# A change to a kernel

A Trainium2 kernel in raw Bass. Each change is traced through the code before it is run; then its result is given, and at the end why.

## The inputs

The reference program's inputs, by name, type and shape:

~~~text
x: float32 [64, 128, 128]
ctx_1024: float32 [64, 77, 128]
fside_BxSxS2_0: float32 [64, 128, 77]
mask_BxSxS2_ff0: float32 [64, 128, 77]
L0_attn_w_qkv: float32 [384, 128]
L0_attn_w_swiglu: float32 [256, 128]
L0_attn_w_out: float32 [128, 128]
L0_xattn_Wq: float32 [128, 128]
L0_xattn_bq: float32 [128]
L0_xattn_Wk: float32 [128, 128]
L0_xattn_bk: float32 [128]
L0_xattn_Wv: float32 [128, 128]
L0_xattn_bv: float32 [128]
L0_xattn_Wo: float32 [128, 128]
L0_xattn_bo: float32 [128]
L0_ffn_router_w: float32 [8, 128]
L0_ffn_expert_bias: float32 [8]
L0_ffn_w1: float32 [8, 256, 128]
L0_ffn_w3: float32 [8, 256, 128]
L0_ffn_w2: float32 [8, 128, 256]
L0_ffn_sw1: float32 [2, 256, 128]
L0_ffn_sw3: float32 [2, 256, 128]
L0_ffn_sw2: float32 [2, 128, 256]
L1_attn_W_in: float32 [128, 512]
L1_attn_b_in: float32 [512]
L1_attn_conv_w: float32 [256, 1, 4]
L1_attn_conv_b: float32 [256]
L1_attn_x_proj_w: float32 [256, 48]
L1_attn_dt_proj_w: float32 [16, 256]
L1_attn_dt_bias: float32 [256]
L1_attn_A_log: float32 [256, 16]
L1_attn_D_param: float32 [256]
L1_attn_W_out: float32 [256, 128]
L1_attn_b_out: float32 [128]
L1_xattn_Wq: float32 [128, 1024]
L1_xattn_bq: float32 [1024]
L1_xattn_Wk: float32 [128, 1024]
L1_xattn_bk: float32 [1024]
L1_xattn_Wv: float32 [128, 1024]
L1_xattn_bv: float32 [1024]
L1_xattn_Wo: float32 [1024, 128]
L1_xattn_bo: float32 [128]
L1_xattn_ln_gamma: float32 [128]
L1_xattn_ln_beta: float32 [128]
L1_ffn_w_gate: float32 [512, 128]
L1_ffn_w_up: float32 [512, 128]
L1_ffn_w_down: float32 [128, 512]
~~~

## The kernel

This version passes the check below. Parts that the changes do not touch are left out, as marked.

~~~python
from contextlib import ExitStack
import numpy as np
import concourse.bass as bass
from concourse import mybir
F32 = mybir.dt.float32
BF16 = mybir.dt.bfloat16
U32 = mybir.dt.uint32
ALU = mybir.AluOpType
ACT = mybir.ActivationFunctionType
AX = mybir.AxisListType
ds = bass.ds
B, T, D = 64, 128, 128
S2 = 77
GB = 4
NG = B // GB
# ... lines 16 to 28 left out
        self.sem = sem
        self.per_pass = per_pass
    def at(self, done, k):
        return done * self.per_pass + k
# ... lines 33 to 42 left out
    def sb(self, name, shape, dt=F32):
        return self.ctx.enter_context(self.nc.sbuf_tensor(name, shape, dt))
# ... lines 45 to 48 left out
    def lasting(self, name, per_pass):
        return Signal(self.ctx.enter_context(self.nc.semaphore(name)), per_pass)
    def sig(self, name, per_pass=1):
        self.own.append(Signal(self.own_ctx.enter_context(self.nc.semaphore(name)), per_pass))
        return self.own[-1]
# ... lines 54 to 115 left out
        def sb(name, shape, dt=F32):
            return ctx.enter_context(nc.sbuf_tensor(name, shape, dt))
# ... lines 118 to 120 left out
        def sig(name, per_pass=1):
            return core.sig(name, per_pass)
# ... lines 123 to 177 left out
        added = sig("a_added")
        measured = sig("a_measured")
# ... lines 180 to 469 left out
def phase_cross0(core):
# ... lines 471 to 475 left out
    with ExitStack() as ctx:
        def sb(name, shape, dt=F32):
            return ctx.enter_context(nc.sbuf_tensor(name, shape, dt))
        def ps(name, shape, dt=F32):
            return ctx.enter_context(nc.psum_tensor(name, shape, dt))
        core.next_signals()
        def sig(name, per_pass=1):
            return core.sig(name, per_pass)
# ... lines 484 to 503 left out
        y_ps = s_ps[:, quads - 1, 384:512]
        scores = s_ps[:, :, 0:per * S2].rearrange("p r (j s) -> p r j s", s=S2)
        prepared = sig("b_prepared", 2)
# ... lines 507 to 697 left out
        def _(pe):
# ... lines 699 to 734 left out
            def mix(i, s, j):
# ... lines 736 to 740 left out
                for r in range(quads):
                    cols = slice(32 * r, 32 * r + 32)
                    first = 32 * r + (128 - dk) * j
# ... lines 744 to 775 left out
def phase_moe(core):
    nc = core.nc
    with ExitStack() as ctx:
        table = [ctx.enter_context(nc.sbuf_tensor(f"m_table{n}", [128, TILES], U32)) for n in range(2)]
        core.y_dram = nc.dram_tensor("m_y_scratch", [2 * B * T, D], F32, kind="Internal").ap()
        route_and_share(core, table)
        run_experts(core, table, core.y_dram)
def route_and_share(core, table):
# ... lines 784 to 787 left out
    with ExitStack() as ctx:
        def sb(name, shape, dt=F32):
            return ctx.enter_context(nc.sbuf_tensor(name, shape, dt))
        def ps(name, shape, dt=F32):
            return ctx.enter_context(nc.psum_tensor(name, shape, dt))
        core.next_signals()
        def sig(name, per_pass=1):
            return core.sig(name, per_pass)
# ... lines 796 to 899 left out
        def _(act):
            def normalise(g):
# ... lines 902 to 904 left out
                for j in range(GB):
                    i = g * GB + j
                    last = nc.scalar.activation(xs[:, g % slots, 0, j, 0:D], x[:, i, :], ACT.Identity,
                                                bias=shift[:, i:i + 1], scale=core.rstd[:, i:i + 1])
# ... lines 909 to 1143 left out
def run_experts(core, table, y_dram):
    nc = core.nc
    halves = 2
    x_slots, w_slots, y_slots = 5, 3, 5
    with ExitStack() as ctx:
        def sb(name, shape, dt=F32):
            return ctx.enter_context(nc.sbuf_tensor(name, shape, dt))
        def ps(name, shape, dt=F32):
            return ctx.enter_context(nc.psum_tensor(name, shape, dt))
        core.next_signals()
        def sig(name, per_pass=1):
            return core.sig(name, per_pass)
# ... lines 1156 to 1170 left out
        up_ready = sig("e_up_ready", halves)
        silu_ready = sig("e_silu_ready", halves)
# ... lines 1173 to 1178 stand in the diff
            eng.wait_ge(slots[t % len(slots)].sem, slots[t % len(slots)].at(t // len(slots), 16))
        def all_scattered(eng, t):
# ... lines 1181 to 1183 left out
        def _(sp):
            for t in range(TILES):
                first = sp.value_load(table[0][0:1, t:t + 1], min_val=0, max_val=8 * REGION)
# ... lines 1187 to 1201 left out
            sp.wait_ge(core.landed["s"].sem, core.landed["s"].value)
            sp.wait_ge(core.landed["c"].sem, core.landed["c"].value)
# ... lines 1204 to 1216 left out
        def _(act):
            def copy_xT(t):
# ... lines 1219 to 1221 left out
                nc.scalar.activation(xT[:, t % 2, :], turn_ps[:, :], ACT.Copy).then_inc(xT_ready.sem, 1)
# ... lines 1223 to 1228 left out
            for t in range(TILES):
                if t + 1 < TILES:
# ... lines 1231 to 1236 stand in the diff
                landed(dve, x_in, t)
                if t >= y_slots:
# ... lines 1239 to 1252 left out
            for t in range(TILES):
                take_index(t)
                hidden(t, 0)
                if t >= 1:
# ... lines 1257 to 1262 stand in the diff
                landed(pe, x_in, t)
                if t >= 1:
                    pe.wait_ge(xT_ready.sem, xT_ready.at(t - 1, 1))
                for j in range(GB):
                    last = nc.tensor.transpose(turn_ps[:, j * 128:(j + 1) * 128], xg[:, t % x_slots, j, 0:D],
                                               core.ident[:, :])
# ... lines 1269 to 1297 left out
def phase_scan(core):
    nc = core.nc
    x = core.x
    halves, states, rank, taps = 2, 16, 16, 4
    deep = 4
# ... lines 1303 to 1315 left out
    with ExitStack() as ctx:
        def sb(name, shape, dt=F32):
            return ctx.enter_context(nc.sbuf_tensor(name, shape, dt))
        def ps(name, shape, dt=F32):
            return ctx.enter_context(nc.psum_tensor(name, shape, dt))
        core.next_signals()
# ... lines 1322 to 1332 stand in the diff
        conv = sb("s_conv", [128, halves, GB, T])
# ... lines 1334 to 1338 left out
        bc_rows = sb("s_bc_rows", [2 * states, GT])
# ... lines 1340 to 1345 left out
        read = sb("s_read", [128, deep, halves, GT])
        soft = conv_sig
        bc_dram = nc.dram_tensor("s_bc_scratch", [NG, 2 * states, GT], F32, kind="Internal").ap()
        decay = ps("s_decay_ps", [128, halves, GB, T])
        state = ps("s_state_ps", [128, halves, GT])
        y_ps = ps("s_y_ps", [128, halves, GT])
        f_ps = ps("s_f_ps", [128, 2, GT])
# ... lines 1353 to 1359 stand in the diff
        query_taken = sig("s_query_taken", 2)
        offset_ready = sig("s_offset_ready")
        offset_taken = sig("s_offset_taken")
        bias_ready = sig("s_bias_ready")
        bias_taken = sig("s_bias_taken")
# ... lines 1365 to 1369 left out
        combined = sig("s_combined", 3)
# ... lines 1371 to 1378 stand in the diff
        xT_ready = sig("s_xT_ready")
        z_ready = sig("s_z_ready", 4)
        z_copied = sig("s_z_copied", 4)
# ... lines 1382 to 1409 left out
        def ahead(g, n):
            return not isinstance(g, int) or g + n < NG
# ... lines 1412 to 1420 left out
        core.vp_dram = nc.dram_tensor("c_vp_scratch", [B * S2, 16 * 128], F32, kind="Internal").ap()
        lot_in = [sig(f"s_lot_in{n}", 16) for n in range(lot_slots)]
        core.lot_out = [sig(f"s_lot_out{n}", 16) for n in range(stages)]
# ... lines 1424 to 1444 left out
        fold_blocks = 8
        def head_rows(h):
            return slice(64 * (h % 2), 64 * (h % 2 + 1))
        def quad_of(w, k, m):
            return w[:, fold_blocks * m + 4 * k:fold_blocks * m + 4 * k + 4, :].rearrange("p h d -> p (h d)")
        block = ctx.enter_context(nc.Block())
# ... lines 1451 to 1466 stand in the diff
                             ).then_inc(bc_stored.sem, 16)
# ... lines 1468 to 1476 left out
            def load_c(g, c):
                slot = c_in[c % 2]
# ... lines 1479 to 1484 left out
                if c >= 2 or behind(g, 1):
                    sp.wait_ge(slot.sem, slot.at(g, 16 * (c // 2)))
                own = slice(states + per_chunk * c, states + per_chunk * (c + 1))
# ... lines 1488 to 1494 stand in the diff
            load_c(0, 0)
# ... lines 1496 to 1499 left out
            def load_lot(j):
                slot = lot_in[j % lot_slots]
                if j >= lot_slots:
                    sp.wait_ge(lot_made.sem, lot_made.at(parts * (j - lot_slots) + parts - 1, 1))
                    sp.wait_ge(slot.sem, slot.at(j // lot_slots, 0))
                sp.dma_start(lotT[:, j % lot_slots, 0:lot_width(j)],
                             core.ins["ctxT"].rearrange("p a s -> p (a s)")[:, 128 * j:128 * j + lot_width(j)]
                             ).then_inc(slot.sem, 16)
# ... lines 1508 to 1543 left out
        def _(pool):
# ... lines 1545 to 1548 left out
            nc.gpsimd.tensor_tensor(centre[:, :], centre[:, :], core.ident[:, :], ALU.add).then_inc(fold_laid.sem, 1)
# ... lines 1550 to 1555 left out
            nc.gpsimd.memset(xT[:, :, 0:taps - 1], 0.0).then_inc(cleared.sem, 1)
            nc.gpsimd.memset(dtT[:, :], 1.0).then_inc(cleared.sem, 1)
            def add_bo(g, s):
                pool.wait_ge(x_normed.sem, x_normed.at(g, 1))
                nc.gpsimd.tensor_tensor(x[:, ds(g * GB, GB), :], xs[:, :, :],
                                        core.w["s_bo"][:, :].unsqueeze(1).broadcast_to([128, GB, 128]),
# ... lines 1562 to 1572 stand in the diff
                if behind(g, 2):
# ... lines 1574 to 1593 left out
            def drive_state(g, s, n):
# ... lines 1595 to 1603 left out
                elif behind(g, 1):
                    pool.wait_ge(scanned.sem, scanned.at(g - 1, 2 * (states + n - drives + 1)))
# ... lines 1606 to 1608 left out
            def read_aside(g, n):
                k = aside.index(n)
                pool.wait_ge(scanned.sem, scanned.at(g, 2 * n + 2))
                slot = c_in[n // per_chunk % 2]
                pool.wait_ge(slot.sem, slot.at(g, 16 * (n // per_chunk // 2 + 1)))
                home = state_aside[:, (g * len(aside) + k) % 2, :, :]
                nc.gpsimd.tensor_tensor(home, home,
# ... lines 1616 to 1627 stand in the diff
                    if n == 7 and ahead(g, 1):
                        gate_res(g + 1, 1 - s)
                    if n == 12 and ahead(g, 1):
                        make_delta(g + 1, 1 - s)
                    if n == 13 and ahead(g, 1):
# ... lines 1633 to 1650 stand in the diff
                nc.scalar.activation(root[:, own], core.rstd[:, own], ACT.Sqrt).then_inc(rooted.sem, 1)
            def normalise(g, s):
                for n, batch in enumerate(batches):
# ... lines 1654 to 1658 left out
                for j in range(GB):
                    last = nc.scalar.activation(xs[:, j, :], x[:, g * GB + j, :], ACT.Identity,
                                                bias=shift[:, ds(g * GB + j, 1)],
                                                scale=core.rstd[:, ds(g * GB + j, 1)])
                last.then_inc(x_normed.sem, 1)
            def copy_xT(g, s):
                act.wait_ge(x_turned.sem, x_turned.at(g, 1))
                if isinstance(g, int) and g == 0:
# ... lines 1667 to 1669 left out
                nc.scalar.activation(xT[:, :, taps - 1:], f0_ps.rearrange("p (b t) -> p b t", t=T),
# ... lines 1671 to 1682 stand in the diff
                    act.wait_ge(res_ready.sem, res_ready.at(g, 0))
                nc.scalar.activation(res[:, m, :], f_ps[:, m, :], ACT.Identity,
                                     bias=core.w["s_b_in"][:, 2 + m:3 + m]).then_inc(z_copied.sem, 1)
            def tanh_conv(g, s):
                act.wait_ge(conv_fixed.sem, conv_fixed.at(g, 1))
                if behind(g, 1):
                    act.wait_ge(u_ready.sem, u_ready.at(g, 0))
                    act.wait_ge(delta_ready.sem, delta_ready.at(g, 0))
                nc.scalar.activation(conv_sig[:, :, :], conv[:, :, :, :].rearrange("p h b t -> p h (b t)"),
                                     ACT.Tanh, scale=0.5).then_inc(conv_th.sem, 1)
            def open_conv(g, s):
                act.wait_ge(conv_th.sem, conv_th.at(g, 1))
                nc.scalar.activation(conv_sig[:, :, :], conv_sig[:, :, :], ACT.Copy, scale=0.5,
                                     bias=0.5).then_inc(conv_gate.sem, 1)
            def tanh_res(g, s):
                act.wait_ge(z_copied.sem, z_copied.at(g, 4))
# ... lines 1699 to 1701 left out
            def open_res(g, s):
                act.wait_ge(res_th.sem, res_th.at(g, 1))
                nc.scalar.activation(res_gate[:, s, :, :], res_gate[:, s, :, :], ACT.Copy, scale=0.5,
                                     bias=0.5).then_inc(res_open.sem, 1)
            def copy_proj(g, s):
# ... lines 1707 to 1710 left out
                nc.scalar.activation(bc_rows[:, :], f0_ps[rows_bc, :], ACT.Copy).then_inc(proj_copied.sem, 1)
                nc.scalar.activation(dtT[0:rank, :], f0_ps[rows_dt, :], ACT.Copy).then_inc(proj_copied.sem, 1)
# ... lines 1713 to 1722 left out
            def soft_exp(g, s):
                act.wait_ge(raw_taken.sem, raw_taken.at(g, 1))
                nc.scalar.activation(soft[:, :, :], soft[:, :, :], ACT.Exp, scale=-1.0).then_inc(soft_steps.sem, 1)
            def soft_ln(g, s):
                act.wait_ge(soft_steps.sem, soft_steps.at(g, 1))
                nc.scalar.activation(soft[:, :, :], soft[:, :, :], ACT.Ln, bias=1.0).then_inc(soft_steps.sem, 1)
            def decay_state(g, s, n):
# ... lines 1730 to 1736 stand in the diff
                        act.wait_ge(scanned.sem, scanned.at(g, 2 * n - 1 + m))
                    elif behind(g, 1):
                        act.wait_ge(scanned.sem, scanned.at(g - 1, 2 * states - 1 + m))
                    nc.scalar.activation(
                        decay[:, m, :, 1:], delta[:, s, m, :].rearrange("p (b t) -> p b t", t=T)[:, :, 1:],
# ... lines 1742 to 1748 stand in the diff
                        tanh_res(g + 1, 1 - s)
                        open_res(g + 1, 1 - s)
                    if n == 2 and ahead(g, 2):
                        copy_xT(g + 2, s)
                    if n == 4 and ahead(g, 1):
                        copy_proj(g + 1, 1 - s)
                    if n == 6 and ahead(g, 1):
# ... lines 1756 to 1772 left out
            def take_lot(unit):
# ... lines 1774 to 1778 left out
                nc.scalar.activation(stage[0:lot_width(j), unit % stages, :], f_ps[0:lot_width(j), bank_of(unit), :],
                                     ACT.Copy).then_inc(lot_taken.sem, 1)
# ... lines 1781 to 1787 left out
            def take_keys(k):
                act.wait_ge(keys_ready.sem, keys_ready.at(0, k + 1))
                act.wait_ge(bias_ready.sem, bias_ready.at(0, 1))
                for m in range(2):
                    last = nc.scalar.activation(quad_of(wqk, k, m), state[:, m, :], ACT.Copy)
                last.then_inc(keys_taken.sem, 1)
            def take_values(k):
                act.wait_ge(values_ready.sem, values_ready.at(0, k + 1))
                act.wait_ge(offset_ready.sem, offset_ready.at(0, 1))
# ... lines 1797 to 1817 stand in the diff
            tanh_conv(0, 0)
            open_conv(0, 0)
            copy_res(0, 0, 0)
# ... lines 1821 to 1886 stand in the diff
                dve.wait_ge(folded.sem, folded.at(n, 1))
                nc.vector.scalar_tensor_tensor(gap[:, own], gap[:, own], D / 4.0, gap[:, own],
                                               ALU.mult, ALU.mult).then_inc(folded.sem, 1)
                dve.wait_ge(folded.sem, folded.at(n, 2))
                nc.vector.tensor_tensor(rstd, rstd, gap[:, own], ALU.add).then_inc(folded.sem, 1)
                dve.wait_ge(folded.sem, folded.at(n, 3))
                nc.vector.tensor_scalar(rstd, rstd, 1.0 / D, LN_EPS, ALU.mult, ALU.add).then_inc(folded.sem, 1)
                nc.vector.tensor_scalar(mean, mean, 0.5, None, ALU.mult)
            def refine(n):
                own = slice(batches[n].start * GB, batches[n].stop * GB)
                rstd = core.rstd[:, own]
                dve.wait_ge(rooted.sem, rooted.at(n, 1))
                nc.vector.reciprocal(root[:, own], root[:, own]).then_inc(folded.sem, 1)
                dve.wait_ge(folded.sem, folded.at(n, 5))
                nc.vector.tensor_tensor(gap[:, own], rstd, root[:, own], ALU.mult).then_inc(folded.sem, 1)
                dve.wait_ge(folded.sem, folded.at(n, 6))
                nc.vector.scalar_tensor_tensor(gap[:, own], gap[:, own], -0.5, root[:, own],
                                               ALU.mult, ALU.mult).then_inc(folded.sem, 1)
                dve.wait_ge(folded.sem, folded.at(n, 7))
                nc.vector.scalar_tensor_tensor(rstd, gap[:, own], 1.5, root[:, own],
                                               ALU.add, ALU.mult).then_inc(folded.sem, 1)
                dve.wait_ge(folded.sem, folded.at(n, 8))
                nc.vector.scalar_tensor_tensor(shift[:, own], core.mean[:, own], -1.0, rstd,
                                               ALU.mult, ALU.mult).then_inc(folded.sem, 1)
            combine(0)
            fold(0)
            combine(1)
# ... lines 1914 to 1927 stand in the diff
                    dve.wait_ge(keys_taken.sem, keys_taken.at(0, 2))
# ... lines 1929 to 1943 left out
            def read_state(g, s, n):
                dve.wait_ge(scanned.sem, scanned.at(g, 2 * n + 2))
                r = turn_of(g, n)
                if r >= deep:
                    dve.wait_ge(summed.sem, summed.at(0, r - deep + 1))
                if n % per_chunk == 0:
                    c = n // per_chunk
                    slot = c_in[c % 2]
                    dve.wait_ge(slot.sem, slot.at(g, 16 * (c // 2 + 1)))
# ... lines 1953 to 1962 left out
            def leave_group(g, s):
                dve.wait_ge(o_ready.sem, o_ready.at(g, 1))
                dve.wait_ge(bo_added.sem, bo_added.at(g, 1))
                here = x[:, ds(g * GB, GB), :].rearrange("p b d -> p (b d)")
                nc.vector.tensor_tensor(here, f1_ps, here, ALU.add).then_inc(x_steps.sem, 1)
            def body(g, s):
                for n in range(states):
# ... lines 1970 to 1975 stand in the diff
                        leave_group(g - 1, 1 - s)
# ... lines 1977 to 1980 left out
        def _(pe):
# ... lines 1982 to 1985 left out
            def bank_left(g, n, bank):
# ... lines 1987 to 1990 left out
                if bank == 0 and 8 <= n < 11 and ahead(g, 2):
                    pe.wait_ge(z_copied.sem, z_copied.at(g + 2, 1))
                if n >= 11 and ahead(g, 2):
                    pe.wait_ge(z_copied.sem, z_copied.at(g + 2, 3 + bank))
                if g == NG - 1 and bank == 1:
                    pe.wait_ge(x_steps.sem, x_steps.at(g - 1, 1))
            def make_lot(g, unit):
                j, part = unit // parts, unit % parts
                _, n, bank, _, _ = lot_at[unit]
                slot = lot_in[j % lot_slots]
                pe.wait_ge(slot.sem, slot.at(j // lot_slots, 16))
# ... lines 2002 to 2008 left out
            def turn(g, s):
                pe.wait_ge(x_normed.sem, x_normed.at(g, 1))
                lot_gone(g - 2, 0, 0)
                if behind(g, 1):
                    pe.wait_ge(z_copied.sem, z_copied.at(g - 1, 3))
                for j in range(GB):
                    last = nc.tensor.transpose(f0_ps[:, j * 128:(j + 1) * 128], xs[:, j, :], core.ident[:, :])
                last.then_inc(x_turned.sem, 1)
            def project_conv(g, s, m):
# ... lines 2018 to 2025 stand in the diff
                    last = nc.tensor.matmul(f_ps[:, m, :], tap_w[:, k, m * 128:(m + 1) * 128], xT[:, :, k:k + T],
                                            start=(k == 0), stop=(k == taps - 1))
                last.then_inc(z_ready.sem, 1)
            def project_res(g, s, m):
                if m == 0:
                    lot_gone(g - 2, 11, 0)
                pe.wait_ge(z_copied.sem, z_copied.at(g, m + 1))
                nc.tensor.matmul(f_ps[:, m, :], core.w["s_w_in"][:, 256 + m * 128:256 + (m + 1) * 128],
                                 xT[:, :, taps - 1:], start=True, stop=True).then_inc(z_ready.sem, 1)
            def project_bc(g, s):
# ... lines 2036 to 2039 left out
                else:
                    pe.wait_ge(z_copied.sem, z_copied.at(g, 3))
# ... lines 2042 to 2045 left out
            def project_dt(g, s):
# ... lines 2047 to 2051 left out
                if ahead(g, 1):
                    pe.wait_ge(z_copied.sem, z_copied.at(g, 4))
                for m in range(halves):
                    last = nc.tensor.matmul(f_ps[:, m, :], core.w["s_dt_proj"][:, m * 128:(m + 1) * 128],
                                            dtT[:, :], start=True, stop=True)
# ... lines 2057 to 2068 stand in the diff
                pe.wait_ge(read_out.sem, read_out.at(0, r + 1))
                for m in range(halves):
                    last = nc.tensor.matmul(y_ps[:, m, :], core.ident[:, :], read[:, r % deep, m, :],
# ... lines 2072 to 2080 left out
            def project_out(g, s):
                pe.wait_ge(y_ready.sem, y_ready.at(g, 1))
                if ahead(g, 2):
                    pe.wait_ge(z_copied.sem, z_copied.at(g + 2, 4))
# ... lines 2085 to 2134 left out
            def fold_bias():
                pe.wait_ge(query_taken.sem, query_taken.at(0, 2))
                for h in range(2 * fold_blocks):
                    b, rows = h // 2, head_rows(h)
                    last = nc.tensor.matmul(decay[:, h % 2, 1, b:b + 1], wqk[rows, b, :],
                                            core.w["c_bk"][rows, b:b + 1], start=True, stop=True)
                last.then_inc(bias_ready.sem, 1)
            def fold_keys(k):
                pe.wait_ge(query_taken.sem, query_taken.at(0, 2))
                if k >= 1:
                    pe.wait_ge(keys_taken.sem, keys_taken.at(0, k))
                for h in range(8 * k, 8 * k + 8):
                    b, rows = h // 2, head_rows(h)
                    last = nc.tensor.matmul(state[:, h % 2, 128 * (b % 4):128 * (b % 4 + 1)],
                                            wqk[rows, fold_blocks + b, :], wqk[rows, b, :], start=True, stop=True)
                last.then_inc(keys_ready.sem, 1)
            def fold_values(k):
                if k >= 1:
                    pe.wait_ge(values_taken.sem, values_taken.at(0, k))
                for h in range(8 * k, 8 * k + 8):
                    b, rows = h // 2, head_rows(h)
                    last = nc.tensor.matmul(y_ps[:, h % 2, 128 * (b % 4):128 * (b % 4 + 1)],
                                            wvo[rows, b, :], wvo[rows, fold_blocks + b, :], start=True, stop=True)
                last.then_inc(values_ready.sem, 1)
# ... lines 2159 to 2178 stand in the diff
            project_res(1, 1, 1)
            around(pe, body)
            project_out(NG - 1, 1)
def phase_cross1(core):
# ... lines 2183 to 2191 left out
    with ExitStack() as ctx:
        def sb(name, shape, dt=F32):
            return ctx.enter_context(nc.sbuf_tensor(name, shape, dt))
        def ps(name, shape, dt=F32):
            return ctx.enter_context(nc.psum_tensor(name, shape, dt))
        core.next_signals()
        def sig(name, per_pass=1):
            return core.sig(name, per_pass)
# ... lines 2200 to 2220 left out
        y_ps = turn_ps[:, 1, 0:128]
# ... lines 2222 to 2242 left out
        measured = sig("c_measured")
# ... lines 2244 to 2258 left out
        for i in range(-begin, B + 2):
            here = []
# ... lines 2261 to 2270 left out
        def _(sp):
# ... lines 2272 to 2279 left out
            def load_values(i):
# ... lines 2281 to 2283 left out
                slot = vp_in[i % vp_slots]
# ... lines 2285 to 2358 left out
        def _(act):
# ... lines 2360 to 2365 left out
            def take_key(u, n):
# ... lines 2367 to 2371 left out
                nc.scalar.activation(k[:, g % 2, h, :], f_ps[:, mine % 2, 0:GB * S2], ACT.Identity,
                                     bias=core.key_bias[:, h:h + 1]).then_inc(front_taken.sem, 1)
# ... lines 2374 to 2395 left out
            def step(i):
                early, middle, late = plan[i]
# ... lines 2398 to 2410 left out
        def _(dve):
# ... lines 2412 to 2463 left out
            def measure(i):
                dve.wait_ge(summed.sem, summed.at(i, 1))
                nc.vector.bn_stats(core.stats[:, i, :], x[:, i, :]).then_inc(measured.sem, 1)
# ... lines 2467 to 2493 left out
        def _(pe):
# ... lines 2495 to 2539 left out
            def mix(i):
                slot = vp_in[i % vp_slots]
# ... lines 2542 to 2547 left out
            def step(i):
                early, middle, late = plan[i]
# ... lines 2550 to 2562 left out
def phase_quantised(core):
# ... lines 2564 to 2571 left out
    with ExitStack() as ctx:
        def sb(name, shape, dt=F32):
            return ctx.enter_context(nc.sbuf_tensor(name, shape, dt))
        def ps(name, shape, dt=F32):
            return ctx.enter_context(nc.psum_tensor(name, shape, dt))
        core.next_signals()
        def sig(name, per_pass=1):
            return core.sig(name, per_pass)
# ... lines 2580 to 2601 left out
        stats = sb("q_stats", [128, GB, 6])
# ... lines 2603 to 2634 left out
        added = sig("q_added", 2)
# ... lines 2636 to 2772 left out
        def _(dve):
# ... lines 2774 to 2848 left out
            def leave(k, g, s):
# ... lines 2850 to 2852 left out
                for e in range(2):
                    here = x[:, ds(g * GB + 2 * s + e, 1), :].rearrange("p a d -> p (a d)")
# ... lines 2855 to 2937 left out
def build(nc, ins, out):
    with ExitStack() as ctx:
        core = Core(nc, ctx, ins, out)
        core.x = core.sb("x", [128, B, 128])
        core.stats = core.sb("stats", [128, B, 6])
        core.mean = core.sb("mean", [128, B])
        core.rstd = core.sb("rstd", [128, B])
        core.stat_gap = core.sb("stat_gap", [128, B])
        core.stat_root = core.sb("stat_root", [128, B])
        core.stat_turn = core.sb("stat_turn", [128, B])
        core.minus_half = core.sb("minus_half", [128, B])
        core.euler = core.sb("euler", [128, 32])
        core.ln_eps = core.sb("ln_eps", [128, 1])
# ... lines 2951 to 2956 stand in the diff
        core.filled = Landed(ctx.enter_context(nc.semaphore("filled")), FILLS)
        core.x_early = [Landed(ctx.enter_context(nc.semaphore(f"x_early{g}")), 1) for g in range(EARLY)]
        core.w = {}
        core.landed = {phase: Landed(ctx.enter_context(nc.semaphore(f"weights_{phase}")), len(names))
# ... lines 2961 to 2983 left out
        self.sem = sem
        self.value = 16 * count
# ... lines 2986 to 2995 left out
def layout(inputs):
# ... lines 2997 to 3011 left out
    return {
# ... lines 3013 to 3034 left out
        "s_taps": c(np.tile(i["L1_attn_conv_w"].reshape(256, 4).T.reshape(1, 4, 256), (128, 1, 1))),
# ... lines 3036 to 3076 left out
~~~

## The check

Each version is built for the chip and then run in the instruction-level simulator with its race detector on. The run must end, and the outputs must be finite and agree with the reference within bounds. A version can fail by a data race, a semaphore race, a deadlock, NaN or inf, wrong values, a read of memory that it has not written, or a refusal by the build. The simulator fills memory that was never written with NaN and refuses most reads of bytes that still belong to an earlier tile. The race detector takes semaphore waits and drains, with what follows from them, as order. Queue order serves between TensorE's matmuls and transposes, except in the row-tile case below; on another engine it does not order a compute instruction's write after an earlier compute instruction's read, whatever the distance. It also counts as data races, when nothing orders them, two engines on one PSUM bank and 32-partition quadrant, reads included; two matmuls from different row tiles of one tiling mode into one bank and quadrant; and two Pool instructions in which different Q7 cores both read or both write the same 16 partitions, the cores being counted from each operand's start partition. A wait on an engine's compute instruction covers its earlier compute instructions. Most reads of SBUF or PSUM bytes last written under another tensor's name are refused, padding included.

## Change 1, to the kernel above

~~~diff
--- before.py
+++ after.py
@@ -1173,6 +1173,8 @@
         h_ready = sig("e_h_ready", halves)
         downed = sig("e_downed")
         indexed = sig("e_indexed")
+        rates = sig("e_rates")
+        prepared = sig("e_prepared", 3)
         y_ready = sig("e_y_ready")
         scattered = [core.lasting(f"e_scattered{n}", 16 * GB) for n in range(y_slots)]
         def landed(eng, slots, t):
@@ -1231,6 +1233,8 @@
                     copy_xT(t + 1)
                 for n in range(halves):
                     open_gate(t, n)
+            act.wait_ge(core.landed["s"].sem, core.landed["s"].value)
+            nc.scalar.activation(core.decay_rate[:, :, :], core.w["s_A_log"][:, :, :], ACT.Exp).then_inc(rates.sem, 1)
         @block.vector
         def _(dve):
             def take_index(t):
@@ -1257,6 +1261,29 @@
                     weigh(t - 1)
                 hidden(t, 1)
             weigh(TILES - 1)
+            dve.wait_ge(core.landed["s"].sem, core.landed["s"].value)
+            nc.vector.tensor_tensor(
+                core.w["s_taps"][:, :, :], core.w["s_w_in"][:, 0:256].unsqueeze(1).broadcast_to([128, 4, 256]),
+                core.w["s_taps"][:, :, :], ALU.mult)
+            nc.vector.tensor_reduce(core.tap_sum[:, :], core.w["s_conv_w"][:, :, :], AX.X, ALU.add)
+            for t in range(3):
+                last = nc.vector.tensor_reduce(core.early[:, :, t:t + 1], core.w["s_conv_w"][:, :, 0:3 - t],
+                                               AX.X, ALU.add)
+            last.then_inc(prepared.sem, 1)
+            dve.wait_ge(prepared.sem, prepared.at(0, 1))
+            nc.vector.tensor_tensor(core.conv_bias[:, :], core.tap_sum[:, :], core.w["s_b_in"][:, 0:halves], ALU.mult)
+            nc.vector.tensor_tensor(core.early[:, :, :], core.early[:, :, :],
+                                    core.w["s_b_in"][:, 0:halves].unsqueeze(2).broadcast_to(
+                                        [128, halves, 3]), ALU.mult).then_inc(prepared.sem, 1)
+            dve.wait_ge(prepared.sem, prepared.at(0, 2))
+            nc.vector.tensor_tensor(core.conv_bias[:, :], core.conv_bias[:, :], core.w["s_conv_b"][:, :],
+                                    ALU.add)
+            nc.vector.tensor_tensor(core.skip_w[:, :, :], core.ident[:, :].unsqueeze(1).broadcast_to([128, halves, 128]),
+                                    core.w["s_D"][:, :].unsqueeze(2).broadcast_to([128, halves, 128]),
+                                    ALU.mult)
+            dve.wait_ge(rates.sem, rates.at(0, 1))
+            nc.vector.tensor_scalar(core.neg_rate[:, :, :], core.decay_rate[:, :, :], -1.0, None,
+                                    ALU.mult)
         @block.tensor
         def _(pe):
             def turn_x(t):
@@ -1322,11 +1349,6 @@
         def sig(name, per_pass=1):
             return core.sig(name, per_pass)
         tap_w = core.w["s_taps"]
-        decay_rate = sb("s_decay_rate", [128, halves, states])
-        tap_sum = sb("s_tap_sum", [128, halves])
-        conv_bias = sb("s_conv_bias", [128, halves])
-        early = sb("s_early", [128, halves, taps - 1])
-        skip_w = sb("s_skip_w", [128, halves, 128])
         shift = sb("s_shift", [128, B])
         xs = sb("s_xs", [128, GB, 128])
         xT = sb("s_xT", [128, GB, taps - 1 + T])
@@ -1353,7 +1375,10 @@
         f0_ps, f1_ps = f_ps[:, 0, :], f_ps[:, 1, :]
         gap, root = core.stat_gap, core.stat_root
         batches = (range(0, 1), range(1, 3), range(3, NG))
-        y_in = [[sig(f"s_y_in{k}{n}", 16) for n in range(deep)] for k in range(2)]
+        added = (range(3, 6), range(6, 9), range(9, 12), range(12, NG))
+        y_in = [[sig(f"s_y_in{k}{n}", 16) for n in range(3)] for k in range(2)]
+        y_added = [[core.lasting(f"s_y_added{k}{n}", 16) for n in range(len(added))] for k in range(2)]
+        measured = sig("s_measured")
         fold_begun = sig("s_fold_begun", 4)
         fold_laid = sig("s_fold_laid", 4)
         query_centred = sig("s_query_centred", 2)
@@ -1371,8 +1396,6 @@
         folded = sig("s_first_folded", 9)
         rooted = sig("s_first_rooted")
         cleared = sig("s_cleared", 2)
-        rates = sig("s_rates")
-        prepared = sig("s_prepared", 6)
         x_normed = sig("s_x_normed")
         bo_added = sig("s_bo_added")
         x_turned = sig("s_x_turned")
@@ -1451,16 +1474,11 @@
         @block.sync
         def _(sp):
             def load_y(g):
-                if g >= deep:
-                    sp.wait_ge(combined.sem, combined.at(g - deep, 2))
                 for k in range(2):
-                    slot = y_in[k][g % deep]
-                    if g >= deep:
-                        sp.wait_ge(slot.sem, slot.at(g // deep, 0))
                     first = k * B * T + g * GT
-                    sp.dma_start(read[:, g % deep, k, :].rearrange("p (b d) -> p b d", b=GB),
+                    sp.dma_start(read[:, g, k, :].rearrange("p (b d) -> p b d", b=GB),
                                  core.y_dram[first:first + GT, :].rearrange("(b p) d -> p b d", b=GB)
-                                 ).then_inc(slot.sem, 16)
+                                 ).then_inc(y_in[k][g].sem, 16)
             def store_rows(g):
                 sp.wait_ge(proj_copied.sem, proj_copied.at(g, 1))
                 sp.dma_start(bc_dram[ds(g, 1), :, :].rearrange("a n t -> (a n) t"), bc_rows[:, :]
@@ -1488,7 +1506,7 @@
                 sp.dma_start(c_sb[:, c % 2, :, :].rearrange("p n t -> p (n t)"),
                              bc_dram[ds(g, 1), own, :].rearrange("a n t -> a (n t)").broadcast_to(
                                  [128, per_chunk * GT])).then_inc(slot.sem, 16)
-            for g in range(NG):
+            for g in range(added[0].start):
                 load_y(g)
             store_rows(0)
             load_b(0, 0)
@@ -1562,11 +1580,9 @@
                                         ALU.add).then_inc(bo_added.sem, 1)
             def fix_conv(g, s):
                 pool.wait_ge(z_copied.sem, z_copied.at(g, halves))
-                if isinstance(g, int) and g == 0:
-                    pool.wait_ge(prepared.sem, prepared.at(0, 4))
                 first = conv[:, :, :, 0:taps - 1]
                 nc.gpsimd.tensor_tensor(first, first,
-                                        early[:, :, :].unsqueeze(2).broadcast_to([128, halves, GB, taps - 1]),
+                                        core.early[:, :, :].unsqueeze(2).broadcast_to([128, halves, GB, taps - 1]),
                                         ALU.subtract).then_inc(conv_fixed.sem, 1)
             def gate_u(g, s):
                 pool.wait_ge(conv_gate.sem, conv_gate.at(g, 1))
@@ -1616,12 +1632,21 @@
                                         c_sb[:, n // per_chunk % 2, n % per_chunk, :].unsqueeze(1).broadcast_to(
                                             [128, halves, GT]),
                                         ALU.mult).then_inc(aside_read.sem, 1)
+            def add_experts(n, k):
+                if k:
+                    pool.wait_ge(y_added[0][n].sem, y_added[0][n].at(0, 16))
+                first, stop = added[n].start * GB, added[n].stop * GB
+                nc.gpsimd.dma_start(x[:, first:stop, :],
+                                    core.y_dram[k * B * T + first * T:k * B * T + stop * T, :].rearrange(
+                                        "(b p) d -> p b d", p=T), accum_op=ALU.add).then_inc(y_added[k][n].sem, 16)
             def body(g, s):
                 for n in range(states):
                     drive_state(g, s, n)
+                    if g == 0 and n == 0:
+                        fix_conv(1, 1)
                     if n - 2 in aside:
                         read_aside(g, n - 2)
-                    if n == 1 and ahead(g, 1):
+                    if n == (1 if g else 2) and ahead(g, 1):
                         gate_u(g + 1, 1 - s)
                     if n == 3 and ahead(g, 2):
                         add_bo(g + 2, s)
@@ -1633,18 +1658,22 @@
                         mult_du(g + 1, 1 - s)
                     if n == 14 and ahead(g, 2):
                         fix_conv(g + 2, s)
+            for n in range(len(added)):
+                add_experts(n, 0)
             add_bo(0, 0)
+            add_experts(0, 1)
+            add_experts(1, 1)
             fix_conv(0, 0)
             gate_u(0, 0)
             add_bo(1, 1)
             gate_res(0, 0)
+            add_experts(2, 1)
+            add_experts(3, 1)
             make_delta(0, 0)
             mult_du(0, 0)
-            fix_conv(1, 1)
             around(pool, body)
         @block.scalar
         def _(act):
-            nc.scalar.activation(decay_rate[:, :, :], core.w["s_A_log"][:, :, :], ACT.Exp).then_inc(rates.sem, 1)
             def take_root(n):
                 own = slice(batches[n].start * GB, batches[n].stop * GB)
                 act.wait_ge(folded.sem, folded.at(n, 4))
@@ -1671,12 +1700,10 @@
                                      ACT.Copy).then_inc(xT_ready.sem, 1)
             def copy_conv(g, s, m):
                 act.wait_ge(z_ready.sem, z_ready.at(g, m + 1))
-                if isinstance(g, int) and g == 0 and m == 0:
-                    act.wait_ge(prepared.sem, prepared.at(0, 4))
                 if m == 0 and behind(g, 1):
                     act.wait_ge(u_ready.sem, u_ready.at(g, 0))
                 nc.scalar.activation(conv[:, m, :, :].rearrange("p b t -> p (b t)"), f_ps[:, m, :], ACT.Identity,
-                                     bias=conv_bias[:, m:m + 1]).then_inc(z_copied.sem, 1)
+                                     bias=core.conv_bias[:, m:m + 1]).then_inc(z_copied.sem, 1)
             def copy_res(g, s, m):
                 act.wait_ge(z_ready.sem, z_ready.at(g, halves + m + 1))
                 if m == 0 and behind(g, 1):
@@ -1730,7 +1757,6 @@
                 if n == 0:
                     act.wait_ge(delta_ready.sem, delta_ready.at(g, 1))
                     if isinstance(g, int) and g == 0:
-                        act.wait_ge(prepared.sem, prepared.at(0, 6))
                         act.wait_ge(decay_cleared.sem, decay_cleared.at(0, 1))
                 for m in range(halves):
                     if n:
@@ -1742,7 +1768,13 @@
                         ACT.Exp, scale=core.neg_rate[:, m, n:n + 1]).then_inc(decay_ready.sem, 1)
             def body(g, s):
                 for n in range(states):
-                    decay_state(g, s, n)
+                    if g or n:
+                        decay_state(g, s, n)
+                    if g == 0 and n == 1:
+                        tanh_conv(1, 1)
+                        open_conv(1, 1)
+                    if g == 0 and n == 9:
+                        take_root(2)
                     for unit in taken_at(g, n, n + 1):
                         take_lot(unit)
                     if n == 5 and ahead(g, 1):
@@ -1797,21 +1829,20 @@
                 for m in range(2):
                     last = nc.scalar.activation(quad_of(wvo, k, m), y_ps[:, m, :], ACT.Copy)
                 last.then_inc(values_taken.sem, 1)
+            def take_bias():
+                act.wait_ge(bias_ready.sem, bias_ready.at(0, 1))
+                for m in range(2):
+                    last = nc.scalar.activation(core.key_bias[:, fold_blocks * m:fold_blocks * (m + 1)],
+                                                decay[:, m, 1, 0:fold_blocks], ACT.Copy)
+                last.then_inc(bias_taken.sem, 1)
             take_query(0)
             take_query(1)
             take_root(0)
             normalise(0, 0)
             act.wait_ge(offset_ready.sem, offset_ready.at(0, 1))
             nc.scalar.activation(core.w["c_bo"][:, :], f1_ps[:, 0:128], ACT.Copy).then_inc(offset_taken.sem, 1)
-            act.wait_ge(bias_ready.sem, bias_ready.at(0, 1))
-            for m in range(2):
-                last = nc.scalar.activation(core.key_bias[:, fold_blocks * m:fold_blocks * (m + 1)],
-                                            decay[:, m, 1, 0:fold_blocks], ACT.Copy)
-            last.then_inc(bias_taken.sem, 1)
             take_root(1)
             copy_xT(0, 0)
-            take_keys(0)
-            take_values(0)
             normalise(1, 1)
             copy_conv(0, 0, 0)
             copy_conv(0, 0, 1)
@@ -1821,66 +1852,52 @@
             copy_res(0, 0, 1)
             tanh_res(0, 0)
             open_res(0, 0)
-            take_keys(1)
             copy_xT(1, 1)
-            take_values(1)
+            take_bias()
             copy_proj(0, 0)
+            take_keys(0)
+            take_values(0)
             take_raw(0, 0)
             soft_exp(0, 0)
             soft_ln(0, 0)
             normalise(2, 0)
+            take_keys(1)
+            take_values(1)
+            decay_state(0, 0, 0)
             copy_conv(1, 1, 0)
             copy_conv(1, 1, 1)
             copy_res(1, 1, 0)
             copy_res(1, 1, 1)
-            tanh_conv(1, 1)
-            open_conv(1, 1)
-            take_root(2)
             around(act, body)
             for unit in taken_at(NG, 0, states):
                 take_lot(unit)
         @block.vector
         def _(dve):
-            nc.vector.tensor_tensor(
-                tap_w[:, :, :], core.w["s_w_in"][:, 0:256].unsqueeze(1).broadcast_to([128, taps, 256]),
-                tap_w[:, :, :], ALU.mult).then_inc(prepared.sem, 1)
-            nc.vector.tensor_reduce(tap_sum[:, :], core.w["s_conv_w"][:, :, :], AX.X, ALU.add)
-            for t in range(taps - 1):
-                last = nc.vector.tensor_reduce(early[:, :, t:t + 1], core.w["s_conv_w"][:, :, 0:taps - 1 - t],
-                                               AX.X, ALU.add)
-            last.then_inc(prepared.sem, 1)
-            dve.wait_ge(prepared.sem, prepared.at(0, 2))
-            nc.vector.tensor_tensor(conv_bias[:, :], tap_sum[:, :], core.w["s_b_in"][:, 0:halves], ALU.mult)
-            nc.vector.tensor_tensor(early[:, :, :], early[:, :, :],
-                                    core.w["s_b_in"][:, 0:halves].unsqueeze(2).broadcast_to(
-                                        [128, halves, taps - 1]), ALU.mult).then_inc(prepared.sem, 1)
-            dve.wait_ge(prepared.sem, prepared.at(0, 3))
-            nc.vector.tensor_tensor(conv_bias[:, :], conv_bias[:, :], core.w["s_conv_b"][:, :],
-                                    ALU.add).then_inc(prepared.sem, 1)
-            nc.vector.tensor_tensor(skip_w[:, :, :], core.ident[:, :].unsqueeze(1).broadcast_to([128, halves, 128]),
-                                    core.w["s_D"][:, :].unsqueeze(2).broadcast_to([128, halves, 128]),
-                                    ALU.mult).then_inc(prepared.sem, 1)
-            dve.wait_ge(rates.sem, rates.at(0, 1))
-            nc.vector.tensor_scalar(core.neg_rate[:, :, :], decay_rate[:, :, :], -1.0, None,
-                                    ALU.mult).then_inc(prepared.sem, 1)
             def combine(g):
                 here = x[:, g * GB:(g + 1) * GB, :].rearrange("p b d -> p (b d)")
                 for k in range(2):
-                    slot = y_in[k][g % deep]
-                    dve.wait_ge(slot.sem, slot.at(g // deep, 16))
+                    dve.wait_ge(y_in[k][g].sem, y_in[k][g].at(0, 16))
                     if k:
                         dve.wait_ge(combined.sem, combined.at(g, 1))
-                    nc.vector.tensor_tensor(here, here, read[:, g % deep, k, :], ALU.add).then_inc(combined.sem, 1)
+                    nc.vector.tensor_tensor(here, here, read[:, g, k, :], ALU.add).then_inc(combined.sem, 1)
                 dve.wait_ge(combined.sem, combined.at(g, 2))
                 for j in range(GB):
                     done = nc.vector.bn_stats(core.stats[:, g * GB + j, :], x[:, g * GB + j, :])
                 done.then_inc(combined.sem, 1)
+            def measure(n):
+                dve.wait_ge(y_added[1][n].sem, y_added[1][n].at(0, 16))
+                for i in range(added[n].start * GB, added[n].stop * GB):
+                    last = nc.vector.bn_stats(core.stats[:, i, :], x[:, i, :])
+                last.then_inc(measured.sem, 1)
             def fold(n):
                 own = slice(batches[n].start * GB, batches[n].stop * GB)
                 mean_even, spread_even = core.stats[:, own, 1], core.stats[:, own, 2]
                 mean_odd, spread_odd = core.stats[:, own, 4], core.stats[:, own, 5]
                 mean, rstd = core.mean[:, own], core.rstd[:, own]
-                dve.wait_ge(combined.sem, combined.at(batches[n].stop - 1, 3))
+                if n < 2:
+                    dve.wait_ge(combined.sem, combined.at(batches[n].stop - 1, 3))
+                else:
+                    dve.wait_ge(measured.sem, measured.at(len(added) - 1, 1))
                 nc.vector.tensor_tensor(gap[:, own], mean_even, mean_odd, ALU.subtract)
                 nc.vector.tensor_tensor(rstd, spread_even, spread_odd, ALU.add).then_inc(folded.sem, 1)
                 nc.vector.tensor_tensor(mean, mean_even, mean_odd, ALU.add)
@@ -1914,14 +1931,11 @@
             refine(0)
             combine(2)
             fold(1)
-            combine(3)
             refine(1)
+            measure(0)
             dve.wait_ge(bias_taken.sem, bias_taken.at(0, 1))
             nc.vector.memset(decay[:, :, :, 0:1], 0.0).then_inc(decay_cleared.sem, 1)
-            for g in range(4, NG):
-                combine(g)
-            fold(2)
-            refine(2)
+            measure(1)
             def scan_state(g, s, n):
                 dve.wait_ge(driven.sem, driven.at(g, n + 1))
                 if g == 0 and n == 0:
@@ -1970,6 +1984,12 @@
                     scan_state(g, s, n)
                     if n not in aside:
                         read_state(g, s, n)
+                    if g == 0 and n in (2, 4):
+                        measure(2 + (n - 2) // 2)
+                    if g == 0 and n == 6:
+                        fold(2)
+                    if g == 0 and n == 9:
+                        refine(2)
                     if n == 0 and behind(g, 1):
                         gate_y(g - 1, 1 - s)
                     if n == 3 and behind(g, 1):
@@ -2018,8 +2038,6 @@
                 lot_gone(g - 2, 8 + m, m)
                 if m == 0:
                     pe.wait_ge(xT_ready.sem, xT_ready.at(g, 1))
-                    if isinstance(g, int) and g == 0:
-                        pe.wait_ge(prepared.sem, prepared.at(0, 1))
                     if behind(g, 1):
                         pe.wait_ge(raw_taken.sem, raw_taken.at(g - 1, 2))
                 for k in range(taps):
@@ -2057,12 +2075,11 @@
                 last.then_inc(raw_ready.sem, 1)
             def skip(g, s):
                 if isinstance(g, int) and g == 0:
-                    pe.wait_ge(prepared.sem, prepared.at(0, 5))
                     pe.wait_ge(values_taken.sem, values_taken.at(0, 2))
                 if behind(g, 1):
                     pe.wait_ge(y_ready.sem, y_ready.at(g - 1, 1))
                 for m in range(halves):
-                    last = nc.tensor.matmul(y_ps[:, m, :], skip_w[:, m, :], u[:, s, m, :], start=True, stop=False)
+                    last = nc.tensor.matmul(y_ps[:, m, :], core.skip_w[:, m, :], u[:, s, m, :], start=True, stop=False)
                 last.then_inc(skipped.sem, 1)
             def sum_state(g, s, n):
                 r = turn_of(g, n)
@@ -2159,20 +2176,20 @@
             centre_query(0)
             centre_query(1)
             fold_offset()
-            fold_values(0)
-            fold_bias()
-            fold_keys(0)
             turn(0, 0)
             project_conv(0, 0, 0)
             pe.wait_ge(offset_taken.sem, offset_taken.at(0, 1))
             project_conv(0, 0, 1)
             project_res(0, 0, 0)
             project_res(0, 0, 1)
-            fold_keys(1)
+            fold_bias()
+            fold_keys(0)
+            fold_values(0)
             turn(1, 1)
-            fold_values(1)
             project_bc(0, 0)
             project_dt(0, 0)
+            fold_keys(1)
+            fold_values(1)
             project_conv(1, 1, 0)
             project_conv(1, 1, 1)
             project_res(1, 1, 0)
@@ -2951,6 +2968,11 @@
         core.neg_rate = core.sb("neg_rate", [128, 2, 16])
         core.rms_eps = core.sb("rms_eps", [128, 2 * GB])
         core.key_bias = core.sb("key_bias", [128, 16])
+        core.decay_rate = core.sb("s_decay_rate", [128, 2, 16])
+        core.tap_sum = core.sb("s_tap_sum", [128, 2])
+        core.conv_bias = core.sb("s_conv_bias", [128, 2])
+        core.early = core.sb("s_early", [128, 2, 3])
+        core.skip_w = core.sb("s_skip_w", [128, 2, 128])
         core.folded = ctx.enter_context(nc.semaphore("folded"))
         core.rooted = ctx.enter_context(nc.semaphore("rooted"))
         core.rows_dram = nc.dram_tensor("m_rows_scratch", [FILLS * 128 * FILL_ROWS, ROW], F32, kind="Internal").ap()
~~~

### Trace

1. Hunks in order.
- run_experts gains `rates` and `prepared` (3), an Exp on ACT, and a DVE tail writing s_taps, tap_sum, early, conv_bias, skip_w, neg_rate.
- phase_scan drops five SBUF tensors and gets `added`, a three-slot `y_in`, eight lasting `y_added` and `measured`; its `rates` and `prepared` go.
- SP: `load_y` only for groups 0 to 2.
- Pool: `add_experts` (accumulating DMA into x); `fix_conv(1,1)` moves into the body; `gate_u(1)` moves to n == 2.
- ACT: decay_state(0,0,0), tanh_conv(1,1), open_conv(1,1), take_root(2), bias, keys and values move.
- DVE: preparation removed; `measure`; fold(2) and refine(2) move into group 0.
- PE: waits on `prepared` go; folds reordered.
- build: five lasting SBUF tensors.

2. Does the DVE tail in run_experts order its own chain? tap_sum and three `early` reductions are written; the last increments prepared to 1. `prepared.at(0, 1)` then covers the earlier reductions. conv_bias is written, `early` is multiplied and increments to 2, and the wait for 2 covers both before conv_bias is updated in place. skip_w needs only ident and s_D. neg_rate waits for rates = 1, which ACT's Exp gives. `prepared` is declared 3 but incremented twice; every wait uses done = 0, so the thresholds are 1 and 2 and the spare is not awaited.

3. Are the weights there? DVE and ACT both wait `core.landed["s"].value` before reading s_ names, and SP already waits on that same signal in this block, so its loads are due by then. The operands are SBUF, start at partition 0, and are broadcast to equal shapes ([128,4,256], [128,2,3], [128,2,128]). The new names are written here before any scan read.

4. Do the scan readers lose an order? copy_conv (ACT), fix_conv (Pool), project_conv and skip (PE) lose their `prepared` waits, and decay_state loses the wait for 6. Their operands now come from the preceding block. The last three DVE writes carry no increment, so the order rests on what closes that block, which is left out. The printed phases already pass core.y_dram this way: `load_y` has no wait on the scatters at the head of its block. That supports a joining point, although the line itself is not printed.

5. The three-slot load: g = 0, 1, 2 use `read[:, g, k, :]` with deep = 4, so no reuse occurs and the dropped slot waits have no purpose. The later writer is read_state at r = 0, 1, 2. combine(g) waits `combined.at(g, 2)` after both reads of slot g, so on DVE the reads are complete before the write. Slot 3 is never loaded and is first written by read_state. Closed.

6. add_experts by numbers: n = 0 gives x[:, 12:24, :] and y rows 1536 to 3072 (k = 0), or 9728 to 11264 (k = 1); the shapes are [128, 12, 128]. n = 3 gives 48:64 and rows up to 8192 and 16384, inside 2*B*T = 16384. An accumulate is legal from GpSimd: the Trainium skill's DMA page ties per-element accumulate to SWDGE. It also warns that two accumulates on the same bytes lose one unless the earlier semaphore is awaited. `pool.wait_ge(y_added[0][n].sem, y_added[0][n].at(0, 16))` precedes every k = 1. Each semaphore has a single 16 increment, so no wait can be met by another DMA. The descriptors are 512-byte runs, 1536 or 2048 per DMA, about 96 or 128 per engine; no count nears a printed limit.

7. Does another x access meet these DMAs? Pool's add_bo(0), add_bo(1), combine and normalise of groups 0 to 2 touch x[:, 0:12, :]. In group 0 the body's add_bo is for group 2. Groups 3 to 15 are read by `measure(n)` after y_added[1][n] = 16, which itself follows k = 0. fold(2) waits `measured.at(3, 1)` = 4, the fourth measure. normalise(3) needs refine(2), hence all of them, provided its left-out wait is on folded as for the other batches.

8. fold counts: each batch gives folded nine increments, and the order is fold0, refine0, fold1, refine1, fold2, refine2, so `folded.at(2, 4)` = 22 and `rooted.at(2, 1)` = 3 are met in order. At group 0, DVE folds at n = 6; ACT runs take_root(2) after decay_state 9; DVE refines after scan 9. DVE's scan 9 needs decay 9, issued before take_root(2). No cycle. If normalise(3) stood on ACT before n = 9 it would wait on a refine that needs take_root(2); its place lies in lines left out. copy_xT(2) at n = 2 uses normalise(2), in the prologue.

9. PE and ACT prologue against each other. PE: project_res(0), fold_bias, fold_keys(0), fold_values(0), turn(1), project_bc(0), project_dt(0), fold_keys(1), fold_values(1), project_conv(1). ACT: copy_res(0), copy_xT(1), take_bias, copy_proj(0), take_keys(0), take_values(0), take_raw, soft steps, normalise(2), take_keys(1), take_values(1), decay_state(0,0,0), copy_conv(1). fold_keys(1) waits keys_taken = 1, given before take_raw; take_raw needs project_dt, which is before fold_keys(1). turn(1) needs normalise(1) and z_copied(0, 3), both earlier on ACT. No cycle appears.

10. PSUM: fold_bias writes decay, take_bias reads it, DVE's memset waits bias_taken, and decay_state waits decay_cleared. scan_state(0,0) waits keys_taken = 2 before touching state, and skip waits values_taken = 2 before y_ps. The row-half matmuls go to separate banks by h % 2. `take_keys` overwrites wqk only after `bias_ready` and `keys_ready`. Closed.

11. Can decay_state(0,0,0) block ACT? It waits delta_ready = 1 from Pool's make_delta(0), whose soft input ACT issued earlier; Pool before it waits only on DMAs and on gate_res(0), served by open_res(0). decay_cleared comes after DVE's measure(0), which needs add_experts(0,1), issued after add_bo(0). DVE then needs add_experts(1,1) for measure(1), next on Pool. No cycle.

12. The group 1 gate: Pool issues drive 0, then fix_conv(1), which waits z_copied for copy_conv(1); ACT has passed decay 0 by then. ACT at n = 1 does decay 1, then tanh_conv(1) waits conv_fixed = 2 and delta 0. Pool at n = 2 runs gate_u(1) after open_conv(1). With the old n == 1 position Pool would only have blocked sooner; at n == 2 nothing it waits for lies behind it. `fix_conv(g + 2)` starts at 2, so fix_conv(1) is issued once. `if g or n` skips exactly the hoisted decay. turn_of's integer result compared with `deep` shows g is a Python integer.

13. Space: lasting growth is 298 fp32, 1192 bytes per partition plus padding, leaving phase_scan unchanged in total but enlarging other phases; no total can be formed. Semaphores: eight lasting are added and three net per-phase ones go; that total cannot be formed either.

14. No printed line yields a fault. The riskiest new access is the second accumulate on x[:, 12:64, :], closed by Pool's wait on y_added[0][n], with its readers closed by `measure`'s wait on y_added[1][n]. What remains open is normalise(3)'s place, the phase join, and the space and semaphore totals. The forecast is a pass.

Verdict before the run: it passes the check (chance of passing: 75 in 100).

### Result

The version passed the check. It also gave the right result on a Trainium2 chip.

## Why change 1 passed

A near version deadlocked:

~~~text
DeadlockException: Deadlock detected!
simulate(): machine quiescent with 8 timeline(s) still parked — deadlock:
  The program has branches, so an instruction said to be still to come may never run.
  Core 0: DVE is stuck at I-15502 (TensorTensor, kernel.py:1279): e_prepared (Sem209) is 1 and must be >= 2. Everything found on this core that adds to it has run; DVE I-15497 (TensorReduce, kernel.py:1270) is the last in program order.
[cut]
~~~

From that version to this one:

~~~diff
--- before.py
+++ after.py
@@ -1275,5 +1275,5 @@
             nc.vector.tensor_tensor(core.early[:, :, :], core.early[:, :, :],
                                     core.w["s_b_in"][:, 0:halves].unsqueeze(2).broadcast_to(
-                                        [128, halves, 3]), ALU.mult)
+                                        [128, halves, 3]), ALU.mult).then_inc(prepared.sem, 1)
             dve.wait_ge(prepared.sem, prepared.at(0, 2))
             nc.vector.tensor_tensor(core.conv_bias[:, :], core.conv_bias[:, :], core.w["s_conv_b"][:, :],
~~~

The moved VectorE preparation is a chain of reads after writes on one engine, and the Trainium skill's VectorE page says queue order does not make such a read safe. `conv_bias` is written from `tap_sum`, then rewritten in place. The multiply of `core.early` stands between them and carries `.then_inc(prepared.sem, 1)`.

`prepared` therefore reaches 1 at the last `early` reduction and 2 at that multiply. `prepared.at(0, 2)` needs 2, and under the check's rule a wait on that multiply also covers the earlier write of `conv_bias`.

The near version lacked only that increment. Its message has DVE I-15502, a TensorTensor, stuck with e_prepared at 1 and 2 required; the last adder was the TensorReduce I-15497. So the order that the wait asks for could never be met. The rule comes from the code and the message: a threshold must be reached by increments that exist. The declared count of 3 adds none; the waits use 0 passes done.

Before the change the same multiply carried an increment, awaited with `prepared.at(0, 3)`, because the tap product had its own. Moving the block dropped that one, so the threshold fell to 2.

The trace in hindsight. The forecast was right. Step 2 decided it: two increments, thresholds 1 and 2, the spare never awaited. That is the count the near run breaks.

Step 11 is false in "Pool before it waits only on DMAs and on gate_res(0)": the printed `add_bo` and `fix_conv` wait on `x_normed` and `z_copied`, and `gate_u` waits on `conv_gate`. ACT issues all their producers before `decay_state(0, 0, 0)`, so its conclusion stands.

Step 13 is false for the whole change in "three net per-phase ones go": phase_scan loses three, but `e_rates` and `e_prepared` add two, so one goes.

Steps 4, 8 and 13 rested on left-out lines; the pass settles the phase join and `normalise(3)` for the simulator, and the space and semaphore totals for the build.

To carry over. When a preparation chain moves to another phase and some of its increments are dropped, recount the remaining increments against every wait's threshold, and check that each increment kept still follows the write its wait protects.
